# Ordering of the ScalarE centred passes through a shared scratch tile, and the per-tile completion count that SyncE and VectorE wait on, in a group-norm plus patch top-k kernel

A Trainium2 kernel in raw Bass, reviewed for correctness before it was run.

## The reference

~~~python
import numpy as np
import jax
import jax.numpy as jnp
def _softmax(x, axis=-1):
    return jax.nn.softmax(x, axis=axis)
def _gelu(x):
    return jax.nn.gelu(x, approximate=True)
def _silu(x):
    return jax.nn.silu(x)
def _sigmoid(x):
    return jax.nn.sigmoid(x)
def _layernorm(x, axis=-1, eps=1e-5):
    m = jnp.mean(x, axis=axis, keepdims=True)
    v = jnp.var(x, axis=axis, keepdims=True)
    return (x - m) / jnp.sqrt(v + eps)
def _scatter_add(tgt, idx, src, axis=0):
    return tgt.at[idx].add(src)
def _segment_sum(src, seg, n):
    return jax.ops.segment_sum(src, seg, n)
kernel_name = 'mk_conv_preact_d1_conv_nchw256_e681e6'
def setup_inputs(seed: int = 0):
    np.random.seed(seed)
    _w = jnp.asarray
    def _rec_inputs():
        import jax
        import jax.numpy as jnp
        _gk = jax.random.key(seed)
        x = 1.508e-05 + 1 * jax.random.normal(jax.random.fold_in(_gk, 1), (4, 256, 256, 256), jnp.float32)
        return x
    x = _rec_inputs()
    def _L0_conv_setup():
        import jax, jax.numpy as jnp
        import numpy as np
        N = 4
        C = 256
        H = 256
        W = 256
        P = 32
        W_GRAD = 0.5
        W_ACT = 0.5
        PROP = 0.5
        def _grad_mag(x):
            n, c, h, w = x.shape
            xf = x.reshape(n * c, 1, h, w)
            gx = jnp.array([[[[-1.0, 0.0, 1.0]]]], dtype=x.dtype)
            gy = jnp.array([[[[-1.0], [0.0], [1.0]]]], dtype=x.dtype)
            dn = ('NCHW', 'OIHW', 'NCHW')
            ex = jax.lax.conv_general_dilated(xf, gx, (1, 1), ((0, 0), (1, 1)), dimension_numbers=dn)
            ey = jax.lax.conv_general_dilated(xf, gy, (1, 1), ((1, 1), (0, 0)), dimension_numbers=dn)
            return (jnp.abs(ex) + jnp.abs(ey)).reshape(n, c, h, w)
        key = jax.random.key(seed)
        x = jax.random.normal(key, (N, C, H, W), dtype=jnp.float32)
        return {'x': x}
    _L0_conv_all = _L0_conv_setup()
    _L0_conv_in = {k: v for k, v in _L0_conv_all.items() if k in ()}
    del _L0_conv_all
    return {
        "x": x,
    }
def reference(x):
    import jax
    import jax.numpy as jnp
    def _L0_conv_ref(x):
        import jax, jax.numpy as jnp
        import numpy as np
        N = 4
        C = 256
        H = 256
        W = 256
        P = 32
        W_GRAD = 0.5
        W_ACT = 0.5
        PROP = 0.5
        def _grad_mag(x):
            n, c, h, w = x.shape
            xf = x.reshape(n * c, 1, h, w)
            gx = jnp.array([[[[-1.0, 0.0, 1.0]]]], dtype=x.dtype)
            gy = jnp.array([[[[-1.0], [0.0], [1.0]]]], dtype=x.dtype)
            dn = ('NCHW', 'OIHW', 'NCHW')
            ex = jax.lax.conv_general_dilated(xf, gx, (1, 1), ((0, 0), (1, 1)), dimension_numbers=dn)
            ey = jax.lax.conv_general_dilated(xf, gy, (1, 1), ((1, 1), (0, 0)), dimension_numbers=dn)
            return (jnp.abs(ex) + jnp.abs(ey)).reshape(n, c, h, w)
        n = x.shape[0]
        nh, nw = (H // P, W // P)
        num_patches = nh * nw
        k = max(1, int(PROP * C))
        s = W_GRAD * _grad_mag(x) + W_ACT * jnp.abs(x)
        sp = s.reshape(n, C, nh, P, nw, P).mean(axis=(3, 5))
        sp = sp.reshape(n, C, num_patches)
        order = jnp.argsort(-sp, axis=1)
        ranks = jnp.argsort(order, axis=1)
        mask = (ranks < k).astype(x.dtype)
        mask_sp = mask.reshape(n, C, nh, nw)[:, :, :, None, :, None]
        out = (x.reshape(n, C, nh, P, nw, P) * mask_sp).reshape(n, C, H, W)
        return out
    def _gn(v, G=32, eps=1e-5):
        B_, C_, H_, W_ = v.shape
        g = v.reshape(B_, G, C_ // G, H_, W_)
        m = jnp.mean(g, axis=(2, 3, 4), keepdims=True)
        s = jnp.var(g, axis=(2, 3, 4), keepdims=True)
        return ((g - m) / jnp.sqrt(s + eps)).reshape(v.shape)
    def _ln_c(v, eps=1e-6):
        m = jnp.mean(v, axis=1, keepdims=True)
        s = jnp.var(v, axis=1, keepdims=True)
        return (v - m) / jnp.sqrt(s + eps)
    def _ln_t(v, eps=1e-5):
        m = jnp.mean(v, axis=-1, keepdims=True)
        s = jnp.var(v, axis=-1, keepdims=True)
        return (v - m) / jnp.sqrt(s + eps)
    def _to_tokens(v):
        B_, C_, H_, W_ = v.shape
        return v.reshape(B_, C_, H_ * W_).transpose(0, 2, 1)
    def _from_tokens(t, like):
        B_, C_, H_, W_ = like.shape
        return t.transpose(0, 2, 1).reshape(B_, C_, H_, W_)
    x = x + _L0_conv_ref(_gn(x))
    return x
_drawn_inputs = setup_inputs
def setup_inputs(seed=0):
    import zlib
    import numpy as np
    out = dict(_drawn_inputs(seed))
    spreads = {}
    factors = {}
    for name, (base, spread) in spreads.items():
        noise = np.random.default_rng([zlib.crc32(name.encode()), seed]).standard_normal(out[name].shape)
        drawn = base * np.exp(spread * noise) if base else spread * noise
        out[name] = jnp.asarray(drawn.astype(out[name].dtype))
    for name, factor in factors.items():
        out[name] = (out[name] * factor).astype(out[name].dtype)
    return out
~~~

## The kernel before

This version failed with a data race:

~~~text
RaceCondition: Single-core race (core 0)
WRITE(junk) without proper synchronization with prior op WRITE(junk) which is Activation instruction #14, but this WRITE is only synchronized with Activation instructions through #7.
Prior Instruction I-1867 : ACT Activation wait:S[minus_mean_ready]>=R[Activation_tmp_1822] out=[dt.float32@junk_set:[[1024, 128], [1, 1024]], dt.float32@sums0_set+16:[[24, 128], [1, 1]]] in=[dt.float32@ring0_set:[[8192, 128], [256, 32], [1, 32]], dt.float32@record0_set+2:[[11, 128], [1, 1]], 1, 0] func=ActivationFunctionType.Abs 
Current Instruction I-1868 : ACT Activation out=[dt.float32@junk_set:[[1024, 128], [1, 1024]], dt.float32@sums0_set+17:[[24, 128], [1, 1]]] in=[dt.float32@ring0_set+32:[[8192, 128], [256, 32], [1, 32]], dt.float32@record0_set+2:[[11, 128], [1, 1]], 1, 0] func=ActivationFunctionType.Abs 
~~~

~~~python
import concourse.bass as bass
from concourse import mybir
from contextlib import ExitStack
FP32 = mybir.dt.float32
BF16 = mybir.dt.bfloat16
ALU = mybir.AluOpType
ACT = mybir.ActivationFunctionType
AX = mybir.AxisListType
IMAGES, CHANNELS, HEIGHT, WIDTH = 4, 256, 256, 256
GROUPS = 32
PATCH = 32
KEPT = CHANNELS // 2
EPS = 1e-5
PARTS = 128
BANDS = HEIGHT // PATCH
COLS = WIDTH // PATCH
TILE_CH = PARTS // BANDS
TILES = CHANNELS // TILE_CH
PIX = PATCH * WIDTH
HALF = PIX // 2
GROUP_PARTS = CHANNELS // GROUPS * BANDS
PATCHES = BANDS * COLS
RING = 3
SLOTS = 3
LOOPED = (TILES - 1) // RING
LAST = TILES - 1
BN = 512
CHUNKS = PIX // BN
PE_PATCHES = 6
ITEMS = 5
ROUNDS = KEPT // 8
DIFF_ITEMS = [(0, 0, 0), (2, 1, PE_PATCHES), (1, 0, 2), (0, 0, 4), (1, 0, 6)]
DIFF_BEFORE = [-1, -3, 0, 1, 3]
ACT_ORDER = [("diff", 0), ("diff", 1), ("diff", 2), ("vertical", 0), ("diff", 3), ("diff", 4), ("diff", 5),
             ("vertical", 1), ("diff", 6), ("diff", 7), ("diff", 8), ("vertical", 2), ("diff", 9),
             ("centred", 0), ("centred", 1), ("vertical", 3), ("centred", 2), ("centred", 3), ("centred", 4),
             ("vertical", 4), ("centred", 5), ("centred", 6), ("vertical", 5), ("centred", 7)]
REC = 3 + COLS
def groupnorm_patch_topk(nc: bass.Bass, x: bass.AP, out: bass.AP):
    ctx = ExitStack()
    with ctx:
        def sb(name, shape, dt=FP32):
            return ctx.enter_context(nc.sbuf_tensor(name, shape, dt))
        def pb(name, shape, dt=FP32):
            return ctx.enter_context(nc.psum_tensor(name, shape, dt))
        def sem(name):
            return ctx.enter_context(nc.semaphore(name))
        ring = [sb(f"ring{b}", [PARTS, PIX]) for b in range(RING)]
        kept = sb("kept", [PARTS, PIX])
        again = [sb(f"again{b}", [PARTS, HALF]) for b in range(SLOTS)]
        diff = [sb(f"diff{b}", [PARTS, PATCH, 2 * PATCH]) for b in range(3)]
        plus = sb("plus", [PARTS, PARTS])
        minus = sb("minus", [PARTS, PARTS])
        from_above = sb("from_above", [PARTS, PARTS])
        from_below = sb("from_below", [PARTS, PARTS])
        at_top = sb("at_top", [PARTS, PARTS])
        at_bottom = sb("at_bottom", [PARTS, PARTS])
        averager = sb("averager", [PARTS, PARTS])
        same_channel = sb("same_channel", [PARTS, TILE_CH])
        same_band = sb("same_band", [PARTS, BANDS])
        same_band16 = sb("same_band16", [PARTS, BANDS], BF16)
        scale = sb("scale", [PARTS, TILES])
        minus_half = sb("minus_half", [PARTS, TILES])
        stats = sb("stats", [PARTS, CHUNKS, 6])
        record = [sb(f"record{b}", [PARTS, REC]) for b in range(RING + 1)]
        sums = [sb(f"sums{b}", [PARTS, 3, COLS]) for b in range(RING + 1)]
        records = sb("records", [PARTS, TILES, REC])
        spread = sb("spread", [PARTS, TILES])
        spread2 = sb("spread2", [PARTS, TILES])
        var = sb("var", [PARTS, TILES])
        rstd = sb("rstd", [PARTS, TILES])
        newton = sb("newton", [PARTS, TILES])
        scores = sb("scores", [PARTS, TILES, COLS])
        largest = sb("largest", [PATCHES, 8])
        coef = sb("coef", [PARTS, TILES, 2, COLS])
        coef_now = sb("coef_now", [PARTS, 2, COLS])
        vertical = [pb(f"vertical{b}", [PARTS, PATCH, PATCH]) for b in range(2)]
        small_bank = pb("small_bank", [PARTS, 512])
        halo_bank = small_bank[:, 0:4 * PATCH].rearrange("p (a w) -> p a w", a=2)
        mean_bank = small_bank[:, 256:512]
        rank_bank = pb("rank_bank", [PARTS, 512])
        score_bank = rank_bank[:, 0:CHANNELS]
        mask_bank = rank_bank[:, CHANNELS:CHANNELS + TILES * COLS]
        junk = pb("junk", [PARTS, PATCH, PATCH])
        idle = diff[2][:].rearrange("p r w -> p (r w)")
        spread_cols = TILES * PATCHES
        by_band = idle[:, 0:spread_cols].rearrange("p (t b w) -> p t b w", b=BANDS, w=COLS)
        chosen = idle[0:PATCHES, spread_cols:].bitcast(BF16).rearrange("p (c b) -> p c b", b=BANDS)
        left = diff[1][0:PATCHES].rearrange("p r w -> p (r w)")[:, 0:CHANNELS]
        constants = sem("constants")
        ring_loaded = [sem(f"ring_loaded{b}") for b in range(RING)]
        kept_loaded = sem("kept_loaded")
        again_loaded = [sem(f"again_loaded{b}") for b in range(SLOTS)]
        again_stored = [sem(f"again_stored{b}") for b in range(SLOTS)]
        kept_stored = sem("kept_stored")
        stats_ready = sem("stats_ready")
        mean_ready = sem("mean_ready")
        minus_mean_ready = sem("minus_mean_ready")
        halo_ready = sem("halo_ready")
        halo_free = sem("halo_free")
        diff_ready = sem("diff_ready")
        diff_free = sem("diff_free")
        vertical_ready = sem("vertical_ready")
        vertical_free = sem("vertical_free")
        analysed = sem("analysed")
        recorded = sem("recorded")
        spread_ready = sem("spread_ready")
        var_ready = sem("var_ready")
        stable_var_ready = sem("stable_var_ready")
        rstd_ready = sem("rstd_ready")
        by_band_ready = sem("by_band_ready")
        gathered = sem("gathered")
        chosen_ready = sem("chosen_ready")
        mask_ready = sem("mask_ready")
        applied = sem("applied")
        finished = sem("finished")
        buffers = [kept, *ring]
        order = [LAST, *range(LAST - RING, LAST)]
        finished_stored = [sem(f"finished_stored{b}") for b in range(len(buffers))]
        refilled = [sem(f"refilled{b}") for b in range(len(buffers))]
        block = ctx.enter_context(nc.Block())
        CONSTANTS = 21
        PER_IMAGE = 2 * TILES
        CREDIT_DIFF, CREDIT_VERTICAL, CREDIT_HALO, CREDIT_RECORDED = ITEMS, 2, 1, 2
        @block.gpsimd
        def _(pool):
            steps = [0]
            def make(ins):
                steps[0] += 1
                ins.then_inc(constants, 1)
                pool.wait_ge(constants, steps[0])
            def diagonal(columns, count, step, base, value):
                make(nc.gpsimd.affine_select(out=columns, in_=columns, compare_op=ALU.not_equal, fill=value,
                                             base=base, pattern=[[-step, count]], channel_multiplier=1))
            def bands(m, band):
                return m[:].rearrange("p (c b) -> p c b", b=BANDS)[:, :, band]
            pool.sem_inc(diff_free, CREDIT_DIFF)
            pool.sem_inc(vertical_free, CREDIT_VERTICAL)
            pool.sem_inc(halo_free, CREDIT_HALO)
            pool.sem_inc(recorded, CREDIT_RECORDED)
            make(nc.gpsimd.memset(minus_half[:], -0.5))
            make(nc.gpsimd.memset(same_channel[:], 1.0))
            make(nc.gpsimd.memset(averager[:], 0.0))
            make(nc.gpsimd.memset(plus[:], 0.0))
            for m in (minus, from_above, from_below, at_top, at_bottom):
                make(nc.gpsimd.memset(m[:], 0.0))
            for first in range(0, PARTS, GROUP_PARTS):
                make(nc.gpsimd.memset(averager[first:first + GROUP_PARTS, first:first + GROUP_PARTS],
                                      1.0 / GROUP_PARTS))
            diagonal(plus[:], PARTS, 1, 0, 1.0)
            diagonal(minus[:], PARTS, 1, 0, -1.0)
            diagonal(bands(at_top, 0), TILE_CH, BANDS, 0, 1.0)
            diagonal(bands(at_bottom, BANDS - 1), TILE_CH, BANDS, 1 - BANDS, 1.0)
            diagonal(from_above[:], PARTS, 1, 1, -1.0)
            diagonal(from_below[:], PARTS, 1, -1, -1.0)
            make(nc.gpsimd.memset(bands(from_above, 0), 0.0))
            make(nc.gpsimd.memset(bands(from_below, BANDS - 1), 0.0))
            make(nc.gpsimd.affine_select(out=same_channel[:], in_=same_channel[:], compare_op=ALU.is_ge, fill=0.0,
                                         base=0, pattern=[[-BANDS, TILE_CH]], channel_multiplier=1))
            make(nc.gpsimd.affine_select(out=same_channel[:], in_=same_channel[:], compare_op=ALU.is_ge, fill=0.0,
                                         base=BANDS - 1, pattern=[[BANDS, TILE_CH]], channel_multiplier=-1))
            assert steps[0] == CONSTANTS
            with pool.Fori(0, IMAGES) as image:
                pool.wait_ge(stable_var_ready, image + 1)
                nc.gpsimd.tensor_tensor(rstd[:], var[:], minus_half[:], ALU.pow).then_inc(rstd_ready, 1)
        @block.sync
        def _(sp):
            def load_tile(tile, buffer, signal):
                sp.dma_start(buffer[:], x[bass.ds(tile, 1)].rearrange("a p f -> p (a f)")).then_inc(signal, 16)
            def load_half(tile, half, slot):
                sp.dma_start(again[slot][:], x[bass.ds(tile, 1), :, half * HALF:(half + 1) * HALF]
                             .rearrange("a p f -> p (a f)")).then_inc(again_loaded[slot], 16)
            def store_tile(tile, buffer, signal):
                sp.dma_start(out[bass.ds(tile, 1)].rearrange("a p f -> p (a f)"), buffer[:]).then_inc(signal, 16)
            def store_half(tile, half, source, signal):
                sp.dma_start(out[bass.ds(tile, 1), :, half * HALF:(half + 1) * HALF]
                             .rearrange("a p f -> p (a f)"), source).then_inc(signal, 16)
            def load_two_ahead(image, g, u):
                tile = TILES * image + RING * g + u
                sp.wait_ge(analysed, tile)
                load_tile(tile + 2, ring[(u + 2) % RING], ring_loaded[(u + 2) % RING])
            def load_again(image, g, q):
                sp.wait_ge(again_stored[q % SLOTS],
                           16 * (2 * LOOPED * image - 2 * LOOPED + 2 * g + q // SLOTS))
                load_half(TILES * image - TILES + RING * g + q // 2, q % 2, q % SLOTS)
            def finish_tile(image, g, u):
                for h in range(2):
                    q = 2 * u + h
                    sp.wait_ge(applied, PER_IMAGE * image - PER_IMAGE + 2 * RING * g + q + 3)
                    store_half(TILES * image - TILES + RING * g + u, h, again[q % SLOTS][:],
                               again_stored[q % SLOTS])
                    if q + 2 < 2 * RING or not (isinstance(g, int) and g == LOOPED - 1):
                        load_again(image, g, q + 2)
            load_tile(0, ring[0], ring_loaded[0])
            load_tile(1, ring[1], ring_loaded[1])
            load_tile(2, ring[2], ring_loaded[2])
            load_two_ahead(0, 0, 1)
            load_two_ahead(0, 0, 2)
            with sp.Fori(1, LOOPED - 1) as g:
                for u in range(RING):
                    load_two_ahead(0, g, u)
            load_two_ahead(0, LOOPED - 1, 0)
            load_tile(LAST, kept, kept_loaded)
            with sp.Fori(1, IMAGES) as image:
                sp.wait_ge(analysed, TILES * image - 3)
                load_tile(TILES * image, ring[0], ring_loaded[0])
                sp.wait_ge(analysed, TILES * image - 2)
                load_tile(TILES * image + 1, ring[1], ring_loaded[1])
                load_again(image, 0, 0)
                load_again(image, 0, 1)
                load_two_ahead(image, 0, 0)
                for h in range(2):
                    sp.wait_ge(applied, PER_IMAGE * image - PER_IMAGE + h + 1)
                    store_half(TILES * image - 1, h, kept[:, h * HALF:(h + 1) * HALF], kept_stored)
                finish_tile(image, 0, 0)
                for u in range(1, RING):
                    load_two_ahead(image, 0, u)
                    finish_tile(image, 0, u)
                with sp.Fori(1, LOOPED - 1) as g:
                    for u in range(RING):
                        load_two_ahead(image, g, u)
                        finish_tile(image, g, u)
                load_two_ahead(image, LOOPED - 1, 0)
                finish_tile(image, LOOPED - 1, 0)
                sp.wait_ge(kept_stored, 32 * image)
                load_tile(TILES * image + LAST, kept, kept_loaded)
                finish_tile(image, LOOPED - 1, 1)
                finish_tile(image, LOOPED - 1, 2)
            base = TILES * (IMAGES - 1)
            resident = TILES - len(buffers)
            def finish(n):
                b = n % len(buffers)
                tile = base + (order[n] if isinstance(n, int) and n < len(buffers) else n - len(buffers))
                sp.wait_ge(finished, n + 1)
                store_tile(tile, buffers[b], finished_stored[b])
            def refill(i, b, stores):
                sp.wait_ge(finished_stored[b], 16 * stores)
                load_tile(base + i, buffers[b], refilled[b])
            finish(0)
            for n in range(1, len(buffers)):
                finish(n)
                refill(n - 1, n - 1, 1)
            with sp.Fori(0, resident // len(buffers) - 1) as k:
                for b in range(len(buffers)):
                    before = (b - 1) % len(buffers)
                    i = len(buffers) * k + b + len(buffers) - 1
                    sp.wait_ge(finished_stored[before], 16 * (k + (2 if before < b else 1)))
                    load_tile(base + i, buffers[before], refilled[before])
                    sp.wait_ge(finished, len(buffers) * k + len(buffers) + b + 1)
                    store_tile(base + len(buffers) * k + b, buffers[b], finished_stored[b])
            rounds = resident // len(buffers)
            refill(resident - 1, len(buffers) - 1, rounds)
            for n in range(TILES - len(buffers), TILES):
                sp.wait_ge(finished, n + 1)
                store_tile(base + n - len(buffers), buffers[n % len(buffers)], finished_stored[n % len(buffers)])
            for b in range(len(buffers)):
                sp.wait_ge(finished_stored[b], 16 * (rounds + 1))
            for slot in range(SLOTS):
                sp.wait_ge(again_stored[slot], 16 * 2 * LOOPED * (IMAGES - 1))
            sp.wait_ge(kept_stored, 32 * (IMAGES - 1))
        @block.tensor
        def _(pe):
            def mean(tile, r):
                pe.wait_ge(stats_ready, tile + 1)
                nc.tensor.matmul(mean_bank[:, 0:1], averager[:], record[r][:, 0:1], start=True, stop=True)\
                    .then_inc(mean_ready, 1)
            def border(target, matrix, halo, edge, minus_mean, accumulate):
                n = halo.shape[1]
                nc.tensor.matmul(target, matrix[:], halo, start=not accumulate, stop=False)
                return nc.tensor.matmul(target, edge[:], minus_mean.broadcast_to([PARTS, n]), start=False, stop=True)
            def differences(tile, buffer, r, before_last):
                rows = buffer[:].rearrange("p (r w) -> p r w", w=WIDTH)
                minus_mean = record[r][:, 2:3]
                pe.wait_ge(minus_mean_ready, tile + 1)
                pe.wait_ge(halo_free, tile + CREDIT_HALO)
                first = PE_PATCHES * PATCH
                border(halo_bank[:, 0, 0:WIDTH - first], from_above, rows[:, PATCH - 1, first:], at_top,
                       minus_mean, False)
                border(halo_bank[:, 1, 0:WIDTH - first], from_below, rows[:, 0, first:], at_bottom,
                       minus_mean, False).then_inc(halo_ready, 1)
                mid = PATCH // 2
                for w in range(PE_PATCHES):
                    if w == PE_PATCHES - 1:
                        before_last()
                    c = slice(w * PATCH, (w + 1) * PATCH)
                    v = vertical[w % 2]
                    pe.wait_ge(vertical_free, PE_PATCHES * tile + w - 1 + CREDIT_VERTICAL)
                    nc.tensor.matmul(v[:, 0:mid, :], plus[:], rows[:, 1:mid + 1, c], start=True, stop=False)
                    nc.tensor.matmul(v[:, 1:mid, :], minus[:], rows[:, 0:mid - 1, c], start=False, stop=False)
                    border(v[:, 0, :], from_above, rows[:, PATCH - 1, c], at_top, minus_mean, True)
                    nc.tensor.matmul(v[:, mid:PATCH, :], plus[:], rows[:, mid - 1:PATCH - 1, c],
                                     start=True, stop=False)
                    nc.tensor.matmul(v[:, mid:PATCH - 1, :], minus[:], rows[:, mid + 1:PATCH, c],
                                     start=False, stop=False)
                    border(v[:, PATCH - 1, :], from_below, rows[:, 0, c], at_bottom, minus_mean, True)\
                        .then_inc(vertical_ready, 1)
            def image_tiles(image):
                with pe.Fori(0, LOOPED - 1) as g:
                    for u in range(RING):
                        tile = TILES * image + RING * g + u
                        differences(tile, ring[u], u, lambda: mean(tile + 1, (u + 1) % RING))
                for u in range(RING):
                    tile = TILES * image + LAST - RING + u
                    differences(tile, ring[u], u, lambda: mean(tile + 1, u + 1))
                differences(TILES * image + LAST, kept, RING, lambda: None)
            def rank(image):
                pe.wait_ge(spread_ready, image + 1)
                nc.tensor.matmul(mean_bank[:, 16:16 + TILES], averager[:], spread[:], start=True, stop=True)\
                    .then_inc(var_ready, 1)
                pe.wait_ge(by_band_ready, image + 1)
                for t in range(TILES):
                    moved = nc.tensor.matmul(score_bank[0:PATCHES, t * TILE_CH:(t + 1) * TILE_CH],
                                             by_band[:, t].rearrange("p b w -> p (b w)"), same_channel[:],
                                             start=True, stop=True)
                moved.then_inc(gathered, 1)
                pe.wait_ge(chosen_ready, image + 1)
                for t in range(TILES):
                    moved = nc.tensor.matmul(mask_bank[:, t * COLS:(t + 1) * COLS],
                                             chosen[:, t * TILE_CH:(t + 1) * TILE_CH, :]
                                             .rearrange("p c b -> p (c b)"),
                                             same_band16[0:PATCHES, :], start=True, stop=True)
                moved.then_inc(mask_ready, 1)
            pe.wait_ge(constants, CONSTANTS)
            mean(0, 0)
            image_tiles(0)
            with pe.Fori(1, IMAGES) as image:
                mean(TILES * image, 0)
                rank(image - 1)
                image_tiles(image)
            rank(IMAGES - 1)
        @block.scalar
        def _(act):
            def sums_of(tile, buffer, r):
                rows = buffer[:].rearrange("p (r w) -> p r w", w=WIDTH)
                act.wait_ge(recorded, tile - 1 + CREDIT_RECORDED)
                for kind, n in ACT_ORDER:
                    if kind == "diff":
                        item, side = divmod(n, 2)
                        slot, which, w = DIFF_ITEMS[item]
                        if side == 0:
                            act.wait_ge(diff_ready, ITEMS * tile + item + 1)
                        v = diff[slot][:, :, side * PATCH:(side + 1) * PATCH]
                        w += side
                        done = nc.scalar.activation(v, v, ACT.Abs, accum_out=sums[r][:, which, w:w + 1])
                        if side == 1:
                            done.then_inc(diff_free, 1)
                    elif kind == "vertical":
                        act.wait_ge(vertical_ready, PE_PATCHES * tile + n + 1)
                        v = vertical[n % 2][:]
                        done = nc.scalar.activation(v, v, ACT.Abs, accum_out=sums[r][:, 1, n:n + 1])
                        done.then_inc(vertical_free, 1)
                    else:
                        if n == 0:
                            act.wait_ge(minus_mean_ready, tile + 1)
                        done = nc.scalar.activation(junk[:], rows[:, :, n * PATCH:(n + 1) * PATCH], ACT.Abs,
                                                    bias=record[r][:, 2:3], accum_out=sums[r][:, 2, n:n + 1])
                done.then_inc(analysed, 1)
            act.wait_ge(constants, CONSTANTS)
            with act.Fori(0, IMAGES) as image:
                with act.Fori(0, LOOPED) as g:
                    for u in range(RING):
                        sums_of(TILES * image + RING * g + u, ring[u], u)
                sums_of(TILES * image + LAST, kept, RING)
        @block.vector
        def _(dve):
            def settle():
                dve.drain()
            def statistics(tile, buffer, r, loaded, count):
                dve.wait_ge(loaded, 16 * count)
                for k in range(CHUNKS):
                    nc.vector.bn_stats(stats[:, k, :], buffer[:, k * BN:(k + 1) * BN])
                settle()
                nc.vector.bn_aggr(record[r][:, 0:2], stats[:]).then_inc(stats_ready, 1)
            def minus_mean(tile, r):
                dve.wait_ge(mean_ready, tile + 1)
                nc.vector.tensor_scalar(record[r][:, 2:3], mean_bank[:, 0:1], -1.0, None, ALU.mult)\
                    .then_inc(minus_mean_ready, 1)
            def differences(tile, buffer, r):
                settle()
                rows = buffer[:].rearrange("p (r w) -> p r w", w=WIDTH)
                nm = record[r][:, 2:3]
                wide = 2 * PATCH
                for item, (slot, which, w) in enumerate(DIFF_ITEMS):
                    d = diff[slot]
                    left_col = w * PATCH
                    dve.wait_ge(diff_free, ITEMS * tile + DIFF_BEFORE[item] + CREDIT_DIFF)
                    if which == 0:
                        lo = 1 if w == 0 else 0
                        hi = wide - 1 if w == COLS - 2 else wide
                        if w == 0:
                            nc.vector.tensor_scalar(d[:, :, 0:1], rows[:, :, 1:2], nm, None, ALU.add)
                        if w == COLS - 2:
                            nc.vector.tensor_scalar(d[:, :, hi:], rows[:, :, WIDTH - 2:WIDTH - 1], nm, None, ALU.add)
                        nc.vector.tensor_tensor(d[:, :, lo:hi], rows[:, :, left_col + lo + 1:left_col + hi + 1],
                                                rows[:, :, left_col + lo - 1:left_col + hi - 1], ALU.subtract)\
                            .then_inc(diff_ready, 1)
                    else:
                        c = slice(left_col, left_col + wide)
                        dve.wait_ge(halo_ready, tile + 1)
                        nc.vector.tensor_tensor(d[:, 0, :], rows[:, 1, c], halo_bank[:, 0, 0:wide], ALU.add)
                        nc.vector.tensor_tensor(d[:, PATCH - 1, :], rows[:, PATCH - 2, c], halo_bank[:, 1, 0:wide],
                                                ALU.add).then_inc(halo_free, 1)
                        nc.vector.tensor_tensor(d[:, 1:PATCH - 1, :], rows[:, 2:PATCH, c], rows[:, 0:PATCH - 2, c],
                                                ALU.subtract).then_inc(diff_ready, 1)
            def read_sums(tile, r):
                dve.wait_ge(analysed, tile + 1)
                nc.vector.tensor_reduce(record[r][:, 3:REC], sums[r][:].rearrange("p k w -> p w k"), AX.X, ALU.add)
            def keep_record(r, t):
                nc.vector.tensor_scalar(records[:, bass.ds(t, 1), :].rearrange("p a k -> p (a k)"), record[r][:],
                                        1.0, None, ALU.mult).then_inc(recorded, 1)
            def fetch_coefficients(t):
                nc.vector.tensor_scalar(coef_now[:].rearrange("p a w -> p (a w)"),
                                        coef[:, bass.ds(t, 1)].rearrange("p t a w -> p (t a w)"),
                                        1.0, None, ALU.mult)
            def apply(pixels, signal):
                rows = pixels.rearrange("p (r w) -> p r w", w=WIDTH)
                for w in range(COLS):
                    v = rows[:, :, w * PATCH:(w + 1) * PATCH]
                    done = nc.vector.tensor_scalar(v, v, coef_now[:, 0, w:w + 1], coef_now[:, 1, w:w + 1],
                                                   ALU.mult, ALU.add)
                done.then_inc(signal, 1)
            def apply_again(image, g, q):
                dve.wait_ge(again_loaded[q % SLOTS],
                            16 * (2 * LOOPED * image - 2 * LOOPED + 2 * g + q // SLOTS + 1))
                apply(again[q % SLOTS][:], applied)
            def step(image, g, u, before, after, count, output):
                tile = TILES * image + RING * g + u
                differences(tile, ring[u], u)
                if before is not None:
                    read_sums(tile - 1, before)
                if output:
                    fetch_coefficients(RING * g + u)
                settle()
                if before is not None:
                    keep_record(before, RING * g + u - 1)
                if output:
                    apply_again(image, g, 2 * u)
                statistics(tile + 1, places[after], after, place_loaded[after], count)
                if output:
                    apply_again(image, g, 2 * u + 1)
                minus_mean(tile + 1, after)
            def image_tiles(image, output):
                loads = LOOPED * image
                step(image, 0, 0, None, 1, loads + 1, output)
                step(image, 0, 1, 0, 2, loads + 1, output)
                step(image, 0, 2, 1, 0, loads + 2, output)
                with dve.Fori(1, LOOPED - 1) as g:
                    for u in range(RING):
                        step(image, g, u, (u - 1) % RING, (u + 1) % RING, loads + g + (u + 1) // RING + 1, output)
                step(image, LOOPED - 1, 0, RING - 1, 1, loads + LOOPED, output)
                step(image, LOOPED - 1, 1, 0, 2, loads + LOOPED, output)
                step(image, LOOPED - 1, 2, 1, RING, image + 1, output)
                tile = TILES * image + LAST
                differences(tile, kept, RING)
                read_sums(tile - 1, RING - 1)
                settle()
                keep_record(RING - 1, LAST - 1)
            def rank(image):
                read_sums(TILES * image + LAST, RING)
                settle()
                keep_record(RING, LAST)
                settle()
                part_mean, part_var, nm = (records[:, :, k] for k in range(3))
                nc.vector.tensor_tensor(spread2[:], part_mean, nm, ALU.add)
                settle()
                nc.vector.tensor_tensor(newton[:], spread2[:], spread2[:], ALU.mult)
                settle()
                nc.vector.tensor_tensor(spread[:], newton[:], part_var, ALU.add).then_inc(spread_ready, 1)
                dve.wait_ge(var_ready, image + 1)
                nc.vector.tensor_scalar(var[:], mean_bank[:, 16:16 + TILES], EPS, None, ALU.add)\
                    .then_inc(stable_var_ready, 1)
                dve.wait_ge(rstd_ready, image + 1)
                nc.vector.tensor_tensor(newton[:], rstd[:], rstd[:], ALU.mult)
                settle()
                nc.vector.tensor_tensor(spread2[:], newton[:], var[:], ALU.mult)
                settle()
                nc.vector.tensor_scalar(newton[:], spread2[:], -0.5, 1.5, ALU.mult, ALU.add)
                settle()
                nc.vector.tensor_tensor(scale[:], rstd[:], newton[:], ALU.mult)
                settle()
                scale3 = scale[:].unsqueeze(2).broadcast_to([PARTS, TILES, COLS])
                nc.vector.tensor_tensor(scores[:], records[:, :, 3:REC], scale3, ALU.mult)
                settle()
                nc.vector.tensor_tensor(by_band,
                                        scores[:].unsqueeze(2).broadcast_to([PARTS, TILES, BANDS, COLS]),
                                        same_band[:].unsqueeze(1).unsqueeze(3)
                                        .broadcast_to([PARTS, TILES, BANDS, COLS]),
                                        ALU.mult).then_inc(by_band_ready, 1)
                dve.wait_ge(gathered, image + 1)
                nc.vector.tensor_copy(left, score_bank[0:PATCHES, :])
                settle()
                with dve.Fori(0, ROUNDS):
                    nc.vector.max(largest[:], left)
                    settle()
                    nc.vector.match_replace(out=left, in_to_replace=largest[:], in_values=left, imm_value=-1.0)
                    settle()
                nc.vector.scalar_tensor_tensor(out=chosen,
                                               in0=left.unsqueeze(2).broadcast_to([PATCHES, CHANNELS, BANDS]),
                                               scalar=0.0,
                                               in1=same_channel[0:PATCHES, 0:BANDS].unsqueeze(1)
                                               .broadcast_to([PATCHES, CHANNELS, BANDS]),
                                               op0=ALU.is_lt, op1=ALU.mult).then_inc(chosen_ready, 1)
                dve.wait_ge(mask_ready, image + 1)
                nc.vector.tensor_tensor(scores[:],
                                        mask_bank.rearrange("p (t w) -> p t w", w=COLS),
                                        scale3, ALU.mult)
                settle()
                nc.vector.tensor_scalar(coef[:, :, 0, :], scores[:], 1.0, None, ALU.add)
                nc.vector.tensor_tensor(coef[:, :, 1, :], scores[:],
                                        nm.unsqueeze(2).broadcast_to([PARTS, TILES, COLS]), ALU.mult)
                settle()
            places = [*ring, kept]
            place_loaded = [*ring_loaded, kept_loaded]
            dve.wait_ge(constants, CONSTANTS)
            nc.vector.tensor_reduce(same_band[:], plus[:].rearrange("p (c b) -> p b c", b=BANDS), AX.X, ALU.add)
            settle()
            nc.vector.tensor_copy(same_band16[:], same_band[:])
            statistics(0, ring[0], 0, ring_loaded[0], 1)
            minus_mean(0, 0)
            image_tiles(0, False)
            with dve.Fori(1, IMAGES) as image:
                statistics(TILES * image, ring[0], 0, ring_loaded[0], LOOPED * image + 1)
                minus_mean(TILES * image, 0)
                rank(image - 1)
                fetch_coefficients(LAST)
                settle()
                apply(kept[:, 0:HALF], applied)
                apply(kept[:, HALF:PIX], applied)
                image_tiles(image, True)
            rank(IMAGES - 1)
            for n, t in enumerate(order):
                fetch_coefficients(t)
                settle()
                apply(buffers[n][:], finished)
            with dve.Fori(0, (TILES - len(buffers)) // len(buffers)) as k:
                for b in range(len(buffers)):
                    fetch_coefficients(len(buffers) * k + b)
                    settle()
                    dve.wait_ge(refilled[b], 16 * (k + 1))
                    apply(buffers[b][:], finished)
def kernel(**inputs):
    import numpy as _np
    import concourse.bacc as _bacc
    from concourse import mybir as _mybir
    from concourse.bass_utils import run_bass_kernel_spmd as _run
    nc = _bacc.Bacc("TRN2", target_bir_lowering=False, num_devices=1)
    a = _np.ascontiguousarray(inputs["x"])
    shape = a.shape
    a = a.reshape(IMAGES * TILES, PARTS, PIX)
    x = nc.dram_tensor("in_x_dram", a.shape, _mybir.dt.from_np(a.dtype), kind="ExternalInput").ap()
    out = nc.dram_tensor("out_0_dram", a.shape, _mybir.dt.from_np(a.dtype), kind="ExternalOutput").ap()
    groupnorm_patch_topk(nc, x, out)
    r = _run(nc, [{"in_x_dram": a}], core_ids=[0])
    return r.results[0]["out_0_dram"].reshape(shape)
~~~

## The change

Eight ScalarE passes per tile take |x − mean| of one patch column each and keep only the accumulated sums, so all of them write the same PSUM scratch tile `junk`. The change gives those writes an explicit order: each centred pass waits on a semaphore `centred` that the previous pass increments, with a starting credit of one. The old per-tile semaphore `analysed` is folded into the new one. SyncE and VectorE now wait for eight increments per tile plus the credit before they reload a ring buffer or read the sums.

~~~diff
--- before.py
+++ after.py
@@ -101,9 +101,9 @@
         diff_ready = sem("diff_ready")
         diff_free = sem("diff_free")
         vertical_ready = sem("vertical_ready")
         vertical_free = sem("vertical_free")
-        analysed = sem("analysed")
+        centred = sem("centred")
         recorded = sem("recorded")
         spread_ready = sem("spread_ready")
         var_ready = sem("var_ready")
         stable_var_ready = sem("stable_var_ready")
@@ -121,8 +121,10 @@
         block = ctx.enter_context(nc.Block())
         CONSTANTS = 21
         PER_IMAGE = 2 * TILES
         CREDIT_DIFF, CREDIT_VERTICAL, CREDIT_HALO, CREDIT_RECORDED = ITEMS, 2, 1, 2
+        CREDIT_CENTRED = 1
+        ANALYSED = COLS
         @block.gpsimd
         def _(pool):
             steps = [0]
             def make(ins):
@@ -137,8 +139,9 @@
             pool.sem_inc(diff_free, CREDIT_DIFF)
             pool.sem_inc(vertical_free, CREDIT_VERTICAL)
             pool.sem_inc(halo_free, CREDIT_HALO)
             pool.sem_inc(recorded, CREDIT_RECORDED)
+            pool.sem_inc(centred, CREDIT_CENTRED)
             make(nc.gpsimd.memset(minus_half[:], -0.5))
             make(nc.gpsimd.memset(same_channel[:], 1.0))
             make(nc.gpsimd.memset(averager[:], 0.0))
             make(nc.gpsimd.memset(plus[:], 0.0))
@@ -176,9 +179,9 @@
                 sp.dma_start(out[bass.ds(tile, 1), :, half * HALF:(half + 1) * HALF]
                              .rearrange("a p f -> p (a f)"), source).then_inc(signal, 16)
             def load_two_ahead(image, g, u):
                 tile = TILES * image + RING * g + u
-                sp.wait_ge(analysed, tile)
+                sp.wait_ge(centred, ANALYSED * (tile) + CREDIT_CENTRED)
                 load_tile(tile + 2, ring[(u + 2) % RING], ring_loaded[(u + 2) % RING])
             def load_again(image, g, q):
                 sp.wait_ge(again_stored[q % SLOTS],
                            16 * (2 * LOOPED * image - 2 * LOOPED + 2 * g + q // SLOTS))
@@ -201,11 +204,11 @@
                     load_two_ahead(0, g, u)
             load_two_ahead(0, LOOPED - 1, 0)
             load_tile(LAST, kept, kept_loaded)
             with sp.Fori(1, IMAGES) as image:
-                sp.wait_ge(analysed, TILES * image - 3)
+                sp.wait_ge(centred, ANALYSED * (TILES * image - 3) + CREDIT_CENTRED)
                 load_tile(TILES * image, ring[0], ring_loaded[0])
-                sp.wait_ge(analysed, TILES * image - 2)
+                sp.wait_ge(centred, ANALYSED * (TILES * image - 2) + CREDIT_CENTRED)
                 load_tile(TILES * image + 1, ring[1], ring_loaded[1])
                 load_again(image, 0, 0)
                 load_again(image, 0, 1)
                 load_two_ahead(image, 0, 0)
@@ -351,11 +354,12 @@
                         done.then_inc(vertical_free, 1)
                     else:
                         if n == 0:
                             act.wait_ge(minus_mean_ready, tile + 1)
+                        act.wait_ge(centred, COLS * tile + n + CREDIT_CENTRED)
                         done = nc.scalar.activation(junk[:], rows[:, :, n * PATCH:(n + 1) * PATCH], ACT.Abs,
                                                     bias=record[r][:, 2:3], accum_out=sums[r][:, 2, n:n + 1])
-                done.then_inc(analysed, 1)
+                        done.then_inc(centred, 1)
             act.wait_ge(constants, CONSTANTS)
             with act.Fori(0, IMAGES) as image:
                 with act.Fori(0, LOOPED) as g:
                     for u in range(RING):
@@ -402,9 +406,9 @@
                                                 ALU.add).then_inc(halo_free, 1)
                         nc.vector.tensor_tensor(d[:, 1:PATCH - 1, :], rows[:, 2:PATCH, c], rows[:, 0:PATCH - 2, c],
                                                 ALU.subtract).then_inc(diff_ready, 1)
             def read_sums(tile, r):
-                dve.wait_ge(analysed, tile + 1)
+                dve.wait_ge(centred, ANALYSED * (tile + 1) + CREDIT_CENTRED)
                 nc.vector.tensor_reduce(record[r][:, 3:REC], sums[r][:].rearrange("p k w -> p w k"), AX.X, ALU.add)
             def keep_record(r, t):
                 nc.vector.tensor_scalar(records[:, bass.ds(t, 1), :].rearrange("p a k -> p (a k)"), record[r][:],
                                         1.0, None, ALU.mult).then_inc(recorded, 1)
~~~

## The check

The check is the build for the chip, then a run in the instruction-level simulator with its race detector on. The run must end, and the outputs must be finite and agree with the reference within bounds. The ways it can end:

A. it passes
B. a data race: two accesses to the same memory (SBUF, PSUM or DRAM) that nothing orders, a PSUM bank conflict among them
C. a semaphore race: a wait that different increments can meet, or an increment or clear that is not ordered with a wait and can change what the wait sees
D. deadlock or hang: instructions wait on each other for ever, whether the build finds the cycle, the simulator stops, or the run times out
E. NaN or inf turns up in an output or on the way
F. wrong values: finite, but they differ from the reference by more than the check allows
G. a read of memory that was never written or still holds another tile's data, or an access out of bounds
H. the build refuses the kernel: no space, an operand or instruction that the hardware rules do not allow, or a check of the builder such as low-precision accumulation
I. the chip stops the program with an error

## The review, before the run

**`junk`.** Only ScalarE touches it. Pass n of a tile waits `centred, COLS * tile + n + CREDIT_CENTRED`, which is the credit plus all 8·tile+n earlier passes. Each pass ends in `done.then_inc(centred, 1)`. The first wait needs 1 and the credit supplies it; the last needs 8·63+7+1 = 512 of a final 513. This closes the reported write-after-write within tiles and across them. An instruction that waits on and increments one semaphore already occurs in `make`.

**Replacing `analysed`.** `("centred", 7)` is last in `ACT_ORDER`, so 8·(tile+1)+1 means the same as the old tile+1. All five uses were converted. In `load_two_ahead`, 8·tile+1 means tile−1 is finished. ScalarE has by then consumed every diff item and vertical patch of tile−1, so VectorE and TensorE are also done with that ring buffer.

**The credit.** Pool adds it before its 21 `constants` increments, and ScalarE waits for all 21 before its first pass. The increments of `centred` are therefore totally ordered. SyncE is the one waiter that never waits on `constants`. Its smallest threshold is 9, which cannot be met without ordered ScalarE increments.

**`sums`.** ScalarE rewrites a `sums` slot three or more tiles later. `recorded, tile - 1 + CREDIT_RECORDED` means records through tile−2 are kept, so `read_sums` of the previous user is complete. The accumulator columns within a tile are disjoint.

**`diff`.** Slot reuse against `DIFF_BEFORE` needs real counts 5t−1, 5t−3, 5t, 5t+1 and 5t+3, which match slots 0, 2, 1, 0, 1. `rank` borrows `diff[1]` and `diff[2]` only after `read_sums` of tile 15. They are rewritten only after `mask_ready`.

**PSUM.** Vertical 4 banks, small 1, rank 1 and `junk` 2 make 8. In `small_bank`, the `mean` matmul follows `stats_ready`, which follows VectorE's halo reads. The next halo follows `minus_mean_ready`, and after `rank` it also follows `by_band_ready`, past the variance read. Later `start=True` matmuls clear bits, not finished data. Vertical reuse at patch p needs p−1 frees, which is correct for two buffers.

**DMA counts.** Each ring buffer gets five loads per image, matching `LOOPED * image`. Each `again` slot gets ten loads and ten stores per image, one in flight at a time. `kept_stored` gains 32 per image and is waited for in full. In the final phase each of the four buffers is stored four times, matching `16 * (rounds + 1)`.

**Deadlock.** Step t needs tile t−1 analysed. That needs `mean(t)` on TensorE, whose statistics come from step t−1. The image boundary and the `finish_tile`/`load_again` interleave also progress. The `centred` wait of a pass needs only the credit and earlier instructions of its own queue.

**VectorE on itself.** Dependent reads are separated by `settle()` or a cross-engine round trip. The exception is the final phase: `apply` reads `coef_now`, and the next `fetch_coefficients` overwrites it with no drain between. That is write-after-read on one in-order engine. The earlier reads have started before the later write, unlike the write-after-write pair that was reported. A detector that demanded completion there would flag it. This spot deserves the least trust, since the earlier run stopped in tile 0 and gives no evidence about it.

**Numerics.** The border signs, halo terms, variance, Newton step and 1+mask·rstd coefficients agree with the reference. The `sums`, `record` and `coef` slots are filled before they are read. The top 128 comes from 16 rounds of 8. Median gaps average about 3e-4 over 256 patch lists, so fp32 summation order could flip one selection. That would touch about 2,048 of 67 million outputs.

**Build.** The change adds only waits and increments of forms already used, with no memory and no extra semaphore.

Chances: A 66, B 14, C 5, D 3, E 1, F 8, G 1, H 1, I 1.

Forecast: A

## The result

The version failed with a data race.

~~~text
RaceCondition: Single-core race (core 0)
WRITE(coef_now) without proper synchronization with prior op READ(coef_now) which is DVE instruction #2864, but this WRITE is only synchronized with DVE instructions through #2863.
Prior Instruction I-3749 : DVE TensorScalarPtr out=[dt.float32@kept_set:[[8192, 128], [256, 32], [1, 32]]] in=[dt.float32@kept_set:[[8192, 128], [256, 32], [1, 32]], dt.float32@coef_now_set:[[16, 128], [1, 1]], dt.float32@coef_now_set+8:[[16, 128], [1, 1]]] op0=AluOpType.mult reverse0=False op1=AluOpType.add reverse1=False apply_transpose=False is_tensor_scalar_addr=False is_scalar_tensor_tensor=False is_tensor_tensor_scan=False negate_second_output=False 
Current Instruction I-3757 : DVE TensorScalarPtr out=[dt.float32@coef_now_set:[[16, 128], [1, 16]]] in=[dt.float32@coef_set+192:[[256, 128], [1, 16]], 1] op0=AluOpType.mult reverse0=False op1=AluOpType.bypass reverse1=False apply_transpose=False is_tensor_scalar_addr=False is_scalar_tensor_tensor=False is_tensor_tensor_scan=False negate_second_output=False 
~~~

## The repair

A later version passed the same check. Against the failing version:

~~~diff
--- before.py
+++ after.py
@@ -533,11 +533,13 @@
                 image_tiles(image, True)
             rank(IMAGES - 1)
             for n, t in enumerate(order):
+                settle()
                 fetch_coefficients(t)
                 settle()
                 apply(buffers[n][:], finished)
             with dve.Fori(0, (TILES - len(buffers)) // len(buffers)) as k:
                 for b in range(len(buffers)):
+                    settle()
                     fetch_coefficients(len(buffers) * k + b)
                     settle()
                     dve.wait_ge(refilled[b], 16 * (k + 1))
~~~

## Which parts matter

Each of these was run through the same check:

- only the part of the repair at lines 536 to 536 (from `fetch_coefficients(t)`) of the failing version: failed with a data race, as before
- only the part of the repair at lines 541 to 541 (from `fetch_coefficients(len(buffers) * k + b)`) of the failing version: failed with a data race, as before

## Why

**The fault.** It lies in the final phase of the VectorE block, which the change under review did not touch:

`for n, t in enumerate(order):`
`    fetch_coefficients(t)`
`    settle()`
`    apply(buffers[n][:], finished)`

`fetch_coefficients` overwrites `coef_now`. `apply` then issues eight `tensor_scalar` passes that read a multiplier and an addend from it. The only `settle()` stands between the fetch and its own `apply`. Nothing stands between that `apply` and the next trip's fetch. The `dve.Fori` loop that follows has the same shape. Its wait on `refilled[b]` comes after the fetch, so it cannot order the fetch with the preceding `apply`.

**The message.** The prior instruction works in place on `kept_set` over 32 rows of 32 columns from offset 0. It reads `coef_now_set` at +0 and at +8. `buffers[0]` is `kept`, and 32 rows is a whole tile, so this is pass w=0 of a final-phase trip over `kept`.

The current instruction reads `coef_set+192`. One tile takes 2·8 = 16 entries of `coef`, so 192 is tile 12. `order` is 15, 12, 13, 14, so this is the fetch of the n=1 trip and the pass belongs to n=0; the `dve.Fori` trips fetch tiles 0 to 11. I-3749 to I-3756 are the eight passes, and I-3757 is the fetch.

The write is "only synchronized with DVE instructions through #2863", and the reader is #2864. That fits the last drain, which stood just before the first pass. The n=0 fetch itself is safe, because `rank` ends in `settle()`.

**Why earlier fetches were accepted.** In `step`, `fetch_coefficients` comes after `differences`, which opens with `settle()`. The fetch for `kept` inside the image loop follows `rank`, which ends in one. Only the final phase lacks a drain between the last readers and the overwrite.

**The repair.** It adds one `settle()` before the fetch in each of the two loops. The drain lets the earlier passes complete before `coef_now` is written again. Both lines are needed. With either one alone the kernel still failed with a data race.

Those two messages are not printed. From the code, the line at 536 alone leaves the `dve.Fori` trips open, and the line at 541 alone leaves trips n=1 to 3 open. In the n=0 trip the new drain repeats the one that ends `rank`.

The repair makes a real completion order, so it does more than quiet the check. Whether any value was ever wrong without it is a separate question that no run answers.

**The change under review.** The `centred` chain is unrelated to this failure. This run passed the earlier `junk` report and reached the final phase. The repaired version's diff leaves the chain as it is, and that version passes.

**Not settled.** Waiting on `finished` in the VectorE stream before each fetch should order the pair too, since the last pass of each `apply` increments it; not run. Two alternating `coef_now` tiles should order it as well, since the `settle()` of the trip between stands after the earlier passes and before the reuse two trips later; not run.

## On a chip

Nothing shown establishes harm on a chip. The Trainium skill (VectorE: DVE Perf Modes) measures a stale read after a write on this engine when no semaphore separates the two, but it reports no case of a later write overtaking an earlier instruction's scalar read, and seven passes stand between the reported pair. The checker's objection is certain; wrong values on silicon are neither shown nor excluded.

## The review in hindsight

The review found the exact spot. It wrote that "`apply` reads `coef_now`, and the next `fetch_coefficients` overwrites it with no drain between", and called it the place that deserves the least trust. It then forecast A and gave B 14.

The step that went wrong was the dismissal: "That is write-after-read on one in-order engine. The earlier reads have started before the later write, unlike the write-after-write pair that was reported." The forecast rested on the detector accepting program order for a read followed by a write, though not for two writes; the review itself added that "A detector that demanded completion there would flag it."

The printed message for `junk` argued against that. It says the write "is only synchronized with Activation instructions through #7", although both accesses were on one engine in program order. That wording counts instructions known to be complete, and nothing in it depends on the first access being a write.

The code gave a second sign. Every other `fetch_coefficients` follows a `settle()` that comes after the previous readers, either the one that opens `differences` or the one that ends `rank`. The final phase was the only exception.

The review's account of the `centred` chain holds: this run got past `junk`.

## What to carry to other kernels

When a race detector has rejected two accesses on one engine, treat program order there as no order, for a write after a read as well as for a write after a write. For each small tile that is refilled in a loop, look for a drain or a semaphore wait on both sides: from the fill to its readers, and from the last reader to the next fill. Look at prologue and epilogue loops separately, since they may lack a drain that the main loop gets from a neighbouring step. A report that stopped a run early says nothing about the code after it.
